# A change to a kernel

A Trainium2 kernel in raw Bass. Each change is traced through the code before it is run; then its result is given, and at the end why.

## The inputs

From the reference program:

~~~python
kernel_name = 'mk_seq_postln_d1_jaxref_r4_720aa2'
~~~

The reference program's inputs, by name, type and shape:

~~~text
L0_attn_x: float32 [8, 512, 256]
L0_attn_Wqkv: float32 [768, 256]
L0_attn_bqkv: float32 [768]
L0_attn_Wout: float32 [256, 256]
L0_attn_bout: float32 [256]
L0_attn_Wimp: float32 [1, 256]
L0_attn_bimp: float32 [1]
L0_attn_Walpha: float32 [16, 256]
L0_attn_balpha: float32 [16]
L0_attn_spike_threshold: float32 []
L0_attn_log_k: float32 [16]
L0_attn_qk_scale: float32 []
L0_ffn_ln1_g: float32 [256]
L0_ffn_ln1_b: float32 [256]
L0_ffn_ln2_g: float32 [256]
L0_ffn_ln2_b: float32 [256]
L0_ffn_Wq: float32 [256, 256]
L0_ffn_Wk: float32 [256, 256]
L0_ffn_Wv: float32 [256, 256]
L0_ffn_Wo: float32 [256, 256]
L0_ffn_Wg: float32 [256, 8]
L0_ffn_W1: float32 [8, 256, 1024]
L0_ffn_b1: float32 [8, 1024]
L0_ffn_W2: float32 [8, 1024, 256]
L0_ffn_b2: float32 [8, 256]
~~~

## The kernel

This version passes the check below. Parts that the changes do not touch are left out, as marked.

~~~python
from contextlib import ExitStack
from math import factorial, log
import concourse.bass as bass
from concourse import mybir
ALU = mybir.AluOpType
ACT = mybir.ActivationFunctionType
AX = mybir.AxisListType
F32 = mybir.dt.float32
F16 = mybir.dt.float16
BF16 = mybir.dt.bfloat16
P = 128
EPS = 1e-5
# ... lines 13 to 20 left out
def build(nc, a, out):
    x_d = a["L0_attn_x"]
    B, T, C = x_d.shape
    H = a["L0_attn_log_k"].shape[0]
    D = C // H
    E, _, F = a["L0_ffn_W1"].shape
    NT = T // P
    N = B * NT
# ... lines 29 to 31 left out
    G = 4
    NG = H // G
# ... lines 34 to 38 left out
    OFF = {3: 0, 2: 512, 0: 896, 1: 1024}
    SW = sum(W)
    REGIONS = [[3], [2, 0], [1]]
    assert D == 16 and NT == 4 and T == 512 and H == 16 and C == 256 and SW == 1280
# ... lines 43 to 49 left out
    PER_E = CH * F
    PIECE = F
# ... lines 52 to 55 left out
    with ExitStack() as top:
# ... lines 57 to 67 left out
        with ExitStack() as ctx:
            SUB = 4
            GROUPS = B * NG
            HEADS = B * H
            PERIOD = SUB * H
            STGS = 3
            NPT = 5
# ... lines 75 to 77 left out
            POS = {0: (0, 0), 1: (512, 0), 3: (896, 384), 2: (1024, 0)}
# ... lines 79 to 90 left out
            xT = sb(ctx, "xT", [P, CH, T])
# ... lines 92 to 101 left out
            QF = sb(ctx, "QFa", [P, 2, T])
            HI = sb(ctx, "HI", [P, 2, T], F16)
            LO = sb(ctx, "LO", [P, 2, T], F16)
            STG = sb(ctx, "STG", [P, STGS, 4, 2, T], F16)
# ... lines 106 to 108 left out
            PT = sb(ctx, "PTa", [P, NPT, SW])
            DG = sb(ctx, "DG", [P, 2, NT, P], F16)
            mn = sb(ctx, "mn", [P, 2, NT])
            yT = sb(ctx, "yTa", [P, T])
            Y = sb(ctx, "Y", [P, 2, NT, C])
            YT = xT
            rin = sb(ctx, "rin", [P, NT, G])
# ... lines 116 to 123 left out
            planes_d = nc.dram_tensor("planes_a_scratch", [2, 2, 4 * CH, P, T], F16, kind="Internal").ap()
            WL = PT[:, :, :].rearrange("p g w -> p (g w)")
# ... lines 126 to 137 left out
            with nc.Block() as block:
                @block.sync
# ... lines 140 to 144 left out
                @block.scalar
# ... lines 146 to 158 left out
                @block.gpsimd
# ... lines 160 to 179 left out
                @block.tensor
# ... lines 181 to 197 left out
                @block.vector
# ... lines 199 to 231 left out
            sq_ready = sem("sq_ready")
            reduced = sem("reduced")
            ea_ready = sem("ea_ready")
            qs_ready = sem("qs_ready")
            qe_ready = sem("qe_ready")
            stat_ready = sem("stat_ready")
            root_ready = sem("root_ready")
            space_ready = sem("space_ready")
            hy_ready = sem("hy_ready")
            hi_ready = sem("hi_ready")
            lo_ready = sem("lo_ready")
            pl_stored = [sem(f"pl_stored_a{i}") for i in range(2)]
            staged = [sem(f"stage_full{i}") for i in range(STGS)]
            m_full = sem("m_full")
            ln_ready = sem("ln_ready")
            clamped = sem("clamped")
            y_ready = sem("y_ready")
            z_ready = sem("z_ready_a")
            hyp_ready = sem("hyp_ready")
            se_full = sem("se_full")
            comb_ready = sem("comb_ready")
            dg_ready = sem("dg_ready")
            tp_full = sem("tp_full")
            p_ready = sem("p_ready")
            av_full = sem("av_full_a")
            yt_out = sem("yt_out_a")
            yr_full = sem("yr_full_a")
            yb_ready = sem("yb_ready")
            var_ready = sem("var_ready")
            sd_ready = sem("sd_ready")
# ... lines 262 to 271 stand in the diff
            def at_batch(n, offset):
                d = n - offset
                return d // PERIOD if d % PERIOD == 0 and 0 <= d // PERIOD < B else None
            def at_group(n, offset):
                d = n - offset
                return d // (SUB * G) if d % (SUB * G) == 0 and 0 <= d // (SUB * G) < GROUPS else None
            def at_norm(n, early, late):
                b = at_batch(n, late)
                if b is not None and b + 3 < B:
                    return b
                b = at_batch(n, early)
                return b if b is not None and b + 3 >= B else None
            nth = {}
            units = {}
            for n in range(BEGIN, END):
                for kind, i, offset in PIECES:
                    b = at_batch(n, offset)
                    if b is not None:
                        nth[kind, i, b] = len(nth)
                        if kind in UNIT:
                            units[kind, i, b] = len(units)
            assert len(nth) == B * len(PIECES)
            def pieces(n, delay, kinds):
                return [(kind, i, at_batch(n - delay, offset)) for kind, i, offset in PIECES
                        if kind in kinds and at_batch(n - delay, offset) is not None]
            with nc.Block() as block:
                @block.sync
                def _(sp):
                    for n in range(BEGIN, END):
                        b = at_batch(n, -80)
# ... lines 302 to 305 left out
                        b = at_batch(n, 90)
# ... lines 307 to 319 left out
                        g = at_group(n, -16)
                        if g is not None:
                            b, gg = g // NG, g % NG
                            if gg == 0:
                                for i in range(2):
                                    sp.wait_ge(pl_stored[i], 32 * 2 * CH * (b + 1))
                            if g >= STGS:
                                sp.wait_ge(se_full, G * NT * (g - STGS + 1))
                            rows = planes_d[b % 2].rearrange("l (o c) (q s r d) t -> l c q s r d o t", c=CH, q=2, s=2, r=2)
                            for s in range(2):
                                for par in range(2):
                                    dst = 64 * par
                                    hi, lo = rows[0, gg // 2, gg % 2, s, par], rows[1, gg // 2, gg % 2, s, par]
                                    sp.dma_start(STG[dst:dst + D, g % STGS, :, s, :], hi).then_inc(staged[g % STGS], 16)
                                    for qk in range(2):
                                        first, second = (hi, lo) if qk == 0 else (lo, hi)
                                        sp.dma_start(STG[dst + D:dst + 2 * D, g % STGS, qk:4:2, s, :],
                                                     first[:, qk:4:2]).then_inc(staged[g % STGS], 16)
                                        sp.dma_start(STG[dst + 2 * D:dst + 3 * D, g % STGS, qk:4:2, s, :],
                                                     second[:, qk:4:2]).then_inc(staged[g % STGS], 16)
                @block.gpsimd
                def _(pool):
                    for n in range(BEGIN, END):
                        s, t = n // SUB, n % SUB
                        h = s - 1
                        if t == 2 and 0 <= h < HEADS:
                            pool.wait_ge(clamped, h + 1)
                            if h >= NYZ:
                                pool.wait_ge(tp_full, 3 * (h - NYZ + 1))
                            pool.tensor_tensor(YZ[:, h % NYZ, :], XL[:, h % NXL, :], XL[:, h % NXL, :], ALU.mult).then_inc(y_ready, 1)
                        for kind, i, b in pieces(n, 2, "q"):
                            if i == 0 and b >= 1:
                                pool.wait_ge(pb_full, nth["h", 3, b - 1] + 1)
# ... lines 353 to 359 stand in the diff
                                pool.wait_ge(pb_full, nth["e", 1, b - 1] + 1)
                            for i in range(NT):
                                q3 = QK[:, i, :].rearrange("p (h d) -> p h d", d=D)
                                pool.tensor_tensor(QE[:, i, :].rearrange("p (h d) -> p h d", d=D), q3[:, 0:H, :],
# ... lines 364 to 370 stand in the diff
                                    q3 = QK[:, i, :].rearrange("p (h d) -> p h d", d=D)
                                    pool.tensor_tensor(HY[:, i, :, :], q3,
                                                       root[:, i, 0:2 * H].unsqueeze(2).broadcast_to([P, 2 * H, D]),
                                                       ALU.mult).then_inc(space_ready, 1)
                        for kind, i, b in pieces(n, 2, "keh"):
                            u = units[kind, i, b]
                            pool.wait_ge(pb_out, nth[kind, i, b] + 1)
                            if u >= 2:
                                pool.wait_ge(pl_stored[u % 2], 32 * (u // 2))
                            pool.tensor_copy(HI[:, u % 2, :], QF[:, u % 2, :]).then_inc(hi_ready, 1)
                            pool.wait_ge(hi_ready, u + 1)
                            pool.tensor_tensor(LO[:, u % 2, :], QF[:, u % 2, :], HI[:, u % 2, :], ALU.subtract).then_inc(lo_ready, 1)
                        b = at_batch(n, 100)
                        if b is not None:
                            pool.wait_ge(xr_loaded, 16 * (b + 1))
                            for i in range(NT):
                                pool.tensor_tensor(XR[:, i, :], XR[:, i, :], bout[:, :], ALU.add).then_inc(xr_ready, 1)
                        b = at_norm(n, 124, 153)
                        if b is not None:
                            pool.wait_ge(rn_ready, b + 1)
                            for i in range(NT):
                                pool.tensor_scalar(X[:, NT * b + i, :], Y[:, b % 2, i, :], rn[:, 0, i:i + 1], rn[:, 1, i:i + 1],
                                                   ALU.mult, ALU.add).then_inc(x_ready, 1)
                @block.scalar
                def _(act):
                    act.preload_act_table_set("natural_log_exp_and_others")
                    for n in range(BEGIN, END):
                        s, t = n // SUB, n % SUB
                        rooted = False
                        if t < 3 and 0 <= s < HEADS:
                            rc = 3 * s + t
                            if t == 0 and s >= NXL:
                                act.wait_ge(z_ready, s - NXL + 1)
                            at = OFF[REGIONS[t][0]]
                            w = sum(W[i] for i in REGIONS[t])
                            act.wait_ge(m_full, rc + 1)
                            act.activation(XL[:, s % NXL, at:at + w], mP[rc % 2][:, 0:w], ACT.Ln, scale=-LOG_GAIN).then_inc(ln_ready, 1)
                        h = s - 5
                        if t < 3 and 0 <= h < HEADS:
                            xc = 3 * h + t
                            if t == 0 and h >= NPT:
                                act.wait_ge(av_full, (h - NPT) // G + 1)
                            at, w = [(0, 512), (512, 512), (1024, 256)][t]
                            act.wait_ge(tp_full, xc + 1)
                            act.activation(PT[:, h % NPT, at:at + w], tP[xc % 2][:, 0:w], ACT.Exp, scale=-1.0).then_inc(p_ready, 1)
                        h = s - 2
                        if 0 <= h < HEADS:
                            i = NT - 1 - t
                            b, hh = h // H, h % H
                            if t == 0:
                                act.wait_ge(z_ready, h + 1)
# ... lines 422 to 428 stand in the diff
                                act.wait_ge(yr_full, g)
                            act.activation(yT[:, :], avP[:, :], ACT.Copy).then_inc(yt_out, 1)
                        for kind, i, b in pieces(n, 1, "xkehy"):
                            p = nth[kind, i, b]
                            act.wait_ge(pb_full, p + 1)
                            if kind == "x":
                                act.activation(xT[:, i, :], mis[:, :], ACT.Copy).then_inc(pb_out, 1)
                            elif kind == "y":
                                act.activation(YT[:, i, :], mis[:, :], ACT.Copy).then_inc(pb_out, 1)
                            else:
                                u = units[kind, i, b]
# ... lines 440 to 450 stand in the diff
                            rooted = True
                        b = at_norm(n, 121, 151)
                        if b is not None:
                            act.wait_ge(var_ready, b + 1)
                            act.activation(sd[:, 0, :], mv[:, :, 1], ACT.Sqrt, bias=epsc[:, :]).then_inc(sd_ready, 1)
                            rooted = True
                        if rooted:
                            act.preload_act_table_set("natural_log_exp_and_others")
                @block.tensor
                def _(pe):
                    def op(h, o, lo, hi):
                        j = h % G
                        depth = R3 + 1 if o >= 2 else R3
                        return STG[64 * (j % 2):64 * (j % 2) + depth, (h // G) % STGS, o, j // 2, lo:hi]
                    def value_rows(i, b, r):
                        for k in range(CH):
                            mm = pe.matmul(mis[:, r * C:(r + 1) * C], xT[:, k, (2 * i + r) * P:(2 * i + r + 1) * P],
                                           WT[:, k, QKW:QKW + C], start=(k == 0), stop=(k == CH - 1))
                        return mm
                    def output_rows(i, b, r):
                        for k in range(CH):
                            mm = pe.matmul(mis[:, r * C:(r + 1) * C], YT[:, k, (2 * i + r) * P:(2 * i + r + 1) * P],
                                           WOT[:, k, :], start=(k == 0), stop=(k == CH - 1))
                        return mm
                    for n in range(BEGIN, END):
                        s, t = n // SUB, n % SUB
                        h = s - 3
                        if 0 <= h < HEADS:
                            i = NT - 1 - t
# ... lines 480 to 485 left out
                        if t < 3 and 0 <= s < HEADS:
                            rc = 3 * s + t
                            if t == 0 and s % G == 0:
                                pe.wait_ge(staged[(s // G) % STGS], 320 * (s // G // STGS + 1))
                            if rc >= 2:
                                pe.wait_ge(ln_ready, rc - 1)
                            at = 0
                            for i in REGIONS[t]:
                                mm = pe.matmul(mP[rc % 2][:, at:at + W[i]], op(s, 2, i * P, (i + 1) * P), op(s, 3, 0, W[i]),
                                               start=True, stop=True)
                                at += W[i]
                            mm.then_inc(m_full, 1)
                        h = s - 5
                        if t < 3 and 0 <= h < HEADS:
                            xc = 3 * h + t
                            if t == 0:
                                pe.wait_ge(dg_ready, h + 1)
                            if xc >= 2:
                                pe.wait_ge(p_ready, xc - 1)
                            first = True
                            for k in ([0], [1, 3], [2])[t]:
                                at = POS[k][1]
                                for i in range(k, NT):
                                    pe.matmul(tP[xc % 2][:, at + (i - k) * P:at + (i - k + 1) * P],
                                              YZ[:, h % NYZ, OFF[i] + k * P:OFF[i] + (k + 1) * P], ident[:, :],
                                              is_transpose=True, start=first, stop=False)
                                    first = False
                            for k in ([0], [1, 3], [2])[t]:
                                at = POS[k][1]
                                mm = pe.matmul(tP[xc % 2][:, at:at + T - k * P], shiftc[:, :],
# ... lines 516 to 523 stand in the diff
                            if k == 0:
                                if g >= 1:
# ... lines 526 to 537 stand in the diff
                            pe.wait_ge(yt_out, g + 1)
                            for i in range(NT):
                                mm = pe.transpose(avP[:, i * P:(i + 1) * P], yT[:, i * P:(i + 1) * P], ident[:, :])
                            mm.then_inc(yr_full, 1)
                        for kind, i, b in pieces(n, 0, "xqakevhyw"):
                            p = nth[kind, i, b]
                            if p >= 1:
                                pe.wait_ge(pb_out, p)
                            if kind == "x":
                                pe.wait_ge(x_loaded, 16 * (b + 1))
                                for r in range(NT):
                                    mm = pe.transpose(mis[:, r * P:(r + 1) * P], XI[:, r, i * P:(i + 1) * P], ident[:, :])
                            elif kind == "q":
                                for k in range(CH):
                                    mm = pe.matmul(mis[:, :], xT[:, k, i * P:(i + 1) * P], WT[:, k, 0:QKW],
                                                   start=(k == 0), stop=(k == CH - 1))
                            elif kind == "a":
                                for r in range(NT):
                                    for k in range(CH):
                                        mm = pe.matmul(mis[:, 32 * r:32 * r + H + 1], xT[:, k, r * P:(r + 1) * P], WT[:, k, 3 * C:WCOL],
                                                       start=(k == 0), stop=(k == CH - 1))
                            elif kind == "v":
                                value_rows(i, b, 0)
                                continue
                            elif kind == "k":
                                for r in range(NT):
                                    mm = pe.transpose(mis[:, r * P:(r + 1) * P], QK[:, r, C + i * P:C + (i + 1) * P], ident[:, :])
                            elif kind == "e":
                                pe.wait_ge(qe_ready, NT * (b + 1))
                                for r in range(NT):
                                    mm = pe.transpose(mis[:, r * P:(r + 1) * P], QE[:, r, i * P:(i + 1) * P], ident[:, :])
                            elif kind == "h":
                                pe.wait_ge(hy_ready, b + 1)
                                for r in range(NT):
                                    hy = HY[:, r, :, :].rearrange("p h d -> p (h d)")
                                    mm = pe.transpose(mis[:, r * P:(r + 1) * P], hy[:, i * P:(i + 1) * P], ident[:, :])
                            elif kind == "y":
                                pe.wait_ge(yb_ready, NG * (b + 1))
                                for r in range(NT):
                                    mm = pe.transpose(mis[:, r * P:(r + 1) * P], Y[:, b % 2, r, i * P:(i + 1) * P], ident[:, :])
                            else:
                                output_rows(i, b, 0)
                                continue
                            mm.then_inc(pb_full, 1)
# ... lines 582 to 588 stand in the diff
                        step[0] += 1
                        ins.then_inc(dve_a, 1)
                        dve.wait_ge(dve_a, step[0])
                    SS, SQ0, A, MK, G1, R2, Q, F2 = (st[:, k, :] for k in (0, 1, 2, 3, 4, 5, 6, 7))
                    al = st[:, 8, 0:NT * (H + 1)].rearrange("p (i h) -> p i h", i=NT)
                    def by_tile(w):
                        return w.rearrange("p (i h) -> p i h", i=NT)
                    for n in range(BEGIN, END):
                        s, t = n // SUB, n % SUB
                        h = s - 2
                        if t == 0 and 0 <= h < HEADS:
                            dve.wait_ge(y_ready, h + 1)
                            dve.scalar_tensor_tensor(YZ[:, h % NYZ, :], YZ[:, h % NYZ, :], CUBIC_LIN, XL[:, h % NXL, :],
                                                     ALU.add, ALU.mult).then_inc(z_ready, 1)
                        h = s - 3
                        if 0 <= h < HEADS:
                            i = NT - 1 - t
                            tc = NT * h + t
                            if t == 0 and h >= 2:
                                dve.wait_ge(dg_ready, h - 1)
                            dve.wait_ge(hyp_ready, tc + 1)
                            dve.wait_ge(se_full, tc + 1)
                            w = YZ[:, h % NYZ, OFF[i]:OFF[i] + W[i]]
                            dve.tensor_tensor_reduce(out=w, in0=SeP[tc % 2][:, 0:W[i]], in1=w, scale=1.0, scalar=3e38,
                                                     op0=ALU.add, op1=ALU.min,
                                                     accum_out=mn[:, h % 2, i:i + 1]).then_inc(comb_ready, 1)
                            if t == NT - 1:
                                dve.wait_ge(comb_ready, tc + 1)
                                if h >= 2:
                                    dve.wait_ge(tp_full, 3 * (h - 1))
# ... lines 619 to 625 left out
                        g = at_group(n, SUB * 10 + 3)
                        if g is not None:
                            dve.wait_ge(yr_full, g + 1)
                            b, at = g // NG, G * (g % NG) * D
                            if g % NG == 0 and b >= 2:
                                dve.wait_ge(x_ready, NT * (b - 1))
                            av = avP[:, :].rearrange("p (i j d) -> p i j d", i=NT, j=G)
                            chain(dve.reciprocal(rin[:, :, :], av[:, :, :, D]))
                            chain(dve.tensor_tensor(rin[:, :, :], rin[:, :, :],
                                                    spk[:, b % 3, :].unsqueeze(2).broadcast_to([P, NT, G]), ALU.mult))
                            dve.tensor_tensor(Y[:, b % 2, :, at:at + G * D].rearrange("p i (j d) -> p i j d", d=D),
                                              av[:, :, :, 0:D], rin[:, :, :].unsqueeze(3).broadcast_to([P, NT, G, D]),
# ... lines 638 to 642 left out
                                    dve.wait_ge(space_ready, NT * b)
                                dve.tensor_tensor(QK[:, i, :], mis[:, :], bias[:, 0:QKW], ALU.add).then_inc(pb_out, 1)
                            elif kind == "a":
                                dve.tensor_tensor(AI[:, 0, :, :], mis[:, 0:32 * NT].rearrange("p (i c) -> p i c", i=NT)[:, :, 0:H + 1],
                                                  bias[:, 3 * C:WCOL].unsqueeze(1).broadcast_to([P, NT, H + 1]),
                                                  ALU.add).then_inc(pb_out, 1)
                            elif kind == "v":
                                if i == 0 and b >= 2:
                                    dve.wait_ge(av_full, NG * (b - 1))
                                for r in range(2):
                                    ins = dve.tensor_tensor(VS[:, b % 2, 2 * i + r, :, 0:D],
                                                            mis[:, r * C:(r + 1) * C].rearrange("p (h d) -> p h d", d=D),
                                                            bias[:, QKW:QKW + C].rearrange("p (h d) -> p h d", d=D), ALU.add)
                                ins.then_inc(pb_out, 1)
                            else:
                                if i == 0:
                                    dve.wait_ge(xr_ready, NT * (b + 1))
                                ins = dve.tensor_tensor(Y[:, b % 2, 2 * i:2 * i + 2, :].rearrange("p i c -> p (i c)"), mis[:, :],
                                                        XR[:, 2 * i:2 * i + 2, :].rearrange("p i c -> p (i c)"), ALU.add)
                                ins.then_inc(pb_out, 1)
                                dve.wait_ge(pb_out, nth[kind, i, b] + 1)
                                if i == 0 and b >= 1:
                                    dve.wait_ge(rn_ready, b)
                                for r in range(2 * i, 2 * i + 2):
                                    chain(dve.bn_stats(bst[:, r, :], Y[:, b % 2, r, :]))
                                    ins = dve.bn_aggr(mv[:, r, :], bst[:, r, :])
                                if i == 1:
                                    ins.then_inc(var_ready, 1)
                        for kind, i, b in pieces(n, 4, "q"):
# ... lines 672 to 678 stand in the diff
                            chain(dve.reciprocal(al, AI[:, 0, :, :]))
                            if b >= 1:
                                dve.wait_ge(qe_ready, NT * b)
# ... lines 682 to 688 stand in the diff
                            chain(dve.tensor_scalar(R2, G1, s2[:, 0:1], None, ALU.mult))
# ... lines 690 to 708 stand in the diff
                            chain(dve.tensor_copy(stat[:, :, 0:2 * H], by_tile(F2)))
# ... lines 710 to 716 stand in the diff
                            dve.tensor_copy(HY[:, :, H:2 * H, 0], root[:, :, 3 * H:4 * H]).then_inc(hy_ready, 1)
                            if b >= 2:
                                dve.wait_ge(hyp_ready, NT * H * (b - 1))
                            chain(dve.tensor_scalar(gsc[:, b % 2, 0, :, :], root[:, :, 4 * H:5 * H], CUBIC_GAIN, None, ALU.mult))
                            chain(dve.tensor_scalar(gsc[:, b % 2, 1, :, :], root[:, :, 4 * H:5 * H], CUBIC_BASE, None, ALU.mult))
                        b = at_norm(n, 122, 152)
                        if b is not None:
                            dve.wait_ge(sd_ready, b + 1)
                            if b >= 1:
                                dve.wait_ge(x_ready, NT * b)
                            chain(dve.reciprocal(rn[:, 0, :], sd[:, 0, :]))
                            dve.scalar_tensor_tensor(rn[:, 1, :], mv[:, :, 0], -1.0, rn[:, 0, :], ALU.mult, ALU.mult).then_inc(rn_ready, 1)
        LG = sb(top, "LG", [P, N, E])
        gcol = sb(top, "gcol", [P, 4, CH])
        with ExitStack() as ctx:
            NP = H // 2
            TP = 2 * NT
            PAIRS = B * NP
            GROUPS = B * NG
            TILES = PAIRS * TP
            LAG = 5 * TP
            AUG = R3 + 2
            SHIFT = 256.0
            RT = NT // 2
            WQ = sb(ctx, "WQ", [P, CH, 3 * C])
            WO = sb(ctx, "WO", [P, CH, C])
            WG = sb(ctx, "WG", [P, CH, E])
            XN = sb(ctx, "XN", [P, NT, C])
            hT = sb(ctx, "hT", [P, 2, CH, T])
            QF = sb(ctx, "QF", [P, 2 * CH, T])
            HI = sb(ctx, "HIb", [P, 2 * CH, T], F16)
            LO = sb(ctx, "LOb", [P, 2 * CH, T], F16)
            STG = sb(ctx, "STGb", [P, 2, 2, NP, T], F16)
            VS = sb(ctx, "VS", [P, 2, NT, H, 32])
            PT = sb(ctx, "PT", [P, 4, 2, NT, T])
# ... lines 752 to 754 left out
            yT = sb(ctx, "yT", [P, T])
            Y = sb(ctx, "Yb", [P, 2, NT, C])
            rin = sb(ctx, "rinb", [P, NT, G])
            YT = sb(ctx, "YTb", [P, CH, T])
# ... lines 759 to 768 left out
            planes_d = nc.dram_tensor("planes_scratch", [2, 2, 2 * CH, P, T], F16, kind="Internal").ap()
# ... lines 770 to 815 left out
            def at_batch(n, step, t):
                d = n - slot(step, t)
                b = d // (NP * TP)
                return b if d % (NP * TP) == 0 and 0 <= b < B else None
            def at_group(n, step, t):
                d = n - slot(step, t)
                g = d // (2 * TP)
                return g if d % (2 * TP) == 0 and 0 <= g < GROUPS else None
# ... lines 824 to 826 left out
            def piece_of(k):
                c, half = k // 2, k % 2
                e, at = c % E, (c % E) * PER_E + half * PIECE
                if c < E:
                    return a["L0_ffn_W1"][e].rearrange("(k p) f -> p k f", p=P)[:, half:half + 1, :], 0, at
                rows = FC // 2
                return a["L0_ffn_W2"][e].rearrange("(k p) c -> p k c", p=P)[:, rows * half:rows * (half + 1), :], 2, at
# ... lines 834 to 837 left out
            for n in range(BEGIN, END):
                for kind, i, step, t in USES:
                    b = at_batch(n, step, t)
# ... lines 841 to 843 left out
            with nc.Block() as block:
                @block.sync
                def _(sp):
# ... lines 847 to 855 left out
                    for n in range(BEGIN, END):
                        k = at_piece(n, 0)
                        if k is not None:
# ... lines 859 to 863 left out
                            w, plane, at = piece_of(k)
                            sp.dma_start(WST.rearrange("p (k c) -> p k c", c=w.shape[2]), w).then_inc(wst_loaded, 16)
                        k = at_piece(n, 10)
                        if k is not None:
                            w, plane, at = piece_of(k)
                            sp.wait_ge(w_low, k + 1)
                            sp.dma_start(wp_d[plane, :, at:at + PIECE], WHI).then_inc(w_stored, 16)
                            sp.dma_start(wp_d[plane + 1, :, at:at + PIECE], WLO).then_inc(w_stored, 16)
                        g = at_group(n, 2, 7)
# ... lines 873 to 883 left out
                        b = at_batch(n, -6, 0)
# ... lines 885 to 890 left out
                        for half in range(2):
                            b = at_batch(n, -5, 2 + 8 * half)
                            if b is None or b >= 2:
                                b = at_batch(n, -3, 3 + 2 * half)
                                b = None if b is None or b < 2 else b
                            if b is not None:
                                if half == 0:
# ... lines 898 to 900 left out
                                par = half
# ... lines 902 to 906 left out
                        b = at_batch(n, 21, 6)
# ... lines 908 to 910 left out
                        b = at_batch(n, 23, 4)
# ... lines 912 to 915 left out
                @block.gpsimd
                def _(pool):
# ... lines 918 to 923 left out
                    for n in range(BEGIN, END):
                        b = at_batch(n, -13, 0)
# ... lines 926 to 932 left out
                        for u in range(2 * CH):
                            b = at_batch(n, -8 + u // 2, 4 + 3 * (u % 2))
# ... lines 935 to 941 left out
                        for half in range(2):
                            b = at_batch(n, 20, 4 * half)
                            if b is not None:
                                rows = slice(RT * half, RT * (half + 1))
                                xr = X[:, NT * b + RT * half:NT * b + RT * (half + 1), :]
                                pool.wait_ge(bank_out, nth["w", half, b] + 1)
                                pool.tensor_tensor(X2[:, rows, :], X2[:, rows, :], xr, ALU.add).then_inc(x2_ready, 1)
                                pool.wait_ge(x2_ready, 2 * b + half + 1)
                                if half == 0 and b >= 1:
                                    pool.wait_ge(stored_x, 16 * b)
                                pool.tensor_tensor(RS[:, rows, :], X2[:, rows, :], xr, ALU.add).then_inc(rs_ready, 1)
                        b = at_batch(n, 22, 3)
# ... lines 954 to 959 left out
                @block.scalar
                def _(act):
                    act.wait_ge(b_loaded, 144)
                    act.wait_ge(b_set, 4)
                    for n in range(BEGIN, END):
# ... lines 965 to 971 left out
                        if 0 <= x < TILES:
# ... lines 973 to 976 left out
                            act.activation(PT[:, p % 4, par, kt, :], tP[x % 3][:, :], ACT.Exp).then_inc(exp_done, 1)
                        g = at_group(n, 8, 0)
# ... lines 979 to 983 left out
                        b = at_batch(n, -14, 1)
# ... lines 985 to 987 left out
                        b = at_batch(n, 22, 0)
# ... lines 989 to 991 left out
                        for kind, i, step, t in USES:
                            b = at_batch(n - 2, step, t)
# ... lines 994 to 1024 left out
                @block.tensor
                def _(pe):
# ... lines 1027 to 1032 left out
                    for n in range(BEGIN, END):
# ... lines 1034 to 1055 left out
                        g = at_group(n, 2, 6)
# ... lines 1057 to 1063 left out
                        for kt in range(NT):
                            g = at_group(n, 7, 2 * kt)
# ... lines 1066 to 1075 left out
                            for j in range(G):
                                mm = pe.matmul(avP[32 * j:32 * (j + 1), :], VS[:, b % 2, kt, G * (g % NG) + j, :],
                                               PT[:, (2 * g + j // 2) % 4, j % 2, kt, :], start=(kt == 0), stop=(kt == NT - 1))
                            if kt == NT - 1:
                                mm.then_inc(av_full, 1)
                        g = at_group(n, 8, 2)
# ... lines 1082 to 1086 left out
                        for kind, i, step, t in USES:
                            b = at_batch(n, step, t)
# ... lines 1089 to 1126 left out
                @block.vector
                def _(dve):
# ... lines 1129 to 1141 left out
                    for n in range(BEGIN, END):
# ... lines 1143 to 1155 left out
                        g = at_group(n, 2, 7)
# ... lines 1157 to 1163 left out
                        g = at_group(n, 8, 4)
                        if g is not None:
                            dve.wait_ge(yr_full, g + 1)
                            b, at = g // NG, G * (g % NG) * D
                            if g % NG == 0 and b >= 2:
                                dve.wait_ge(bank_full, nth["y", 1, b - 2] + 1)
                            av = avP[:, :].rearrange("p (i j d) -> p i j d", i=NT, j=G)
                            chain(dve.reciprocal(rin[:, :, :], av[:, :, :, D]))
                            dve.tensor_tensor(Y[:, b % 2, :, at:at + G * D].rearrange("p i (j d) -> p i j d", d=D), av[:, :, :, 0:D],
                                              rin[:, :, :].unsqueeze(3).broadcast_to([P, NT, G, D]), ALU.mult).then_inc(by_ready, 1)
                        for i in range(NT):
                            b = at_batch(n, -15, 2 * i)
# ... lines 1176 to 1179 left out
                        b = at_batch(n, -14, 3)
# ... lines 1181 to 1185 left out
                        for i in range(NT):
                            b = at_batch(n, 20 + i // 2, 4 * (i % 2) + (3 if i < 2 else 2))
# ... lines 1188 to 1192 left out
                        b = at_batch(n, 22, 2)
# ... lines 1194 to 1198 left out
        with ExitStack() as ctx:
# ... lines 1200 to 1226 left out
            at = [sum(counts[:n]) for n in range(9)]
            keys, tilen, rown, blkn, part, coln, spare, rise = [nums[:, at[n]:at[n + 1]] for n in range(8)]
# ... lines 1229 to 1299 left out
            with nc.Block() as block:
                @block.sync
# ... lines 1302 to 1325 left out
                @block.gpsimd
                def _(pool):
                    pool.memset(tri[:, :], 1.0).then_inc(cst, 1)
                    pool.memset(ones[:, :], 1.0).then_inc(cst, 1)
                    for n, (pattern, base, step) in enumerate([([[ROWS, KEYS]], 0, 0), ([[1, SLOTS]], 0, 0), ([[1, P]], 0, 0), ([[1, BLOCKS]], 0, 0),
                                                               ([[1, 1]], 0, 1), ([[1, COLS]], 1, 0), ([[P, BLOCKS]], COLS * P + P, 1), ([[-1, E]], E, 0)]):
                        pool.iota(intsc[:, at[n]:at[n + 1]], pattern=pattern, base=base, channel_multiplier=step).then_inc(cst, 1)
# ... lines 1333 to 1359 left out
                @block.scalar
                def _(act):
# ... lines 1362 to 1364 left out
                    for k in range(2):
                        half = slice(N * k, N * (k + 1))
                        act.wait_ge(blk_ready, k + 1)
                        act.activation(blkval[:, half, 0, :], blkhot[:, half, :], ACT.Copy, scale=part).then_inc(part_ready, 1)
# ... lines 1369 to 1411 left out
                @block.tensor
# ... lines 1413 to 1488 left out
                @block.vector
                def _(dve):
# ... lines 1491 to 1509 left out
                    def prefix(src, bufs, n, at):
                        d, turn = 1, 0
                        while d < n:
                            dst = bufs[turn]
                            chain(dve.tensor_copy(at(dst, 0, d), at(src, 0, d)))
                            chain(dve.tensor_tensor(at(dst, d, n), at(src, d, n), at(src, 0, n - d), ALU.add))
# ... lines 1516 to 1553 left out
                    def hot(out, numbers, width, at0, half):
                        return dve.tensor_tensor(out, numbers.unsqueeze(1).broadcast_to([P, N, width]),
                                                 pos[:, at0, half].unsqueeze(2).broadcast_to([P, N, width]), ALU.is_equal)
                    for k in range(2):
                        half = slice(N * k, N * (k + 1))
                        hot(blkhot[:, half, :], blkn, BLOCKS, 1, half).then_inc(blk_ready, 1)
                        hot(rowhot[:, half, :], rown, P, 2, half).then_inc(row_ready, 1)
                        dve.wait_ge(blk_ready, k + 1)
                        dve.tensor_tensor(blkval[:, half, 1, :], blkhot[:, half, :], coln[:, half].unsqueeze(2).broadcast_to([P, N, BLOCKS]),
# ... lines 1563 to 1637 left out
                    def offset(b):
# ... lines 1639 to 1641 left out
                    for b in range(B):
# ... lines 1643 to 1652 left out
                        if b >= 1:
                            offset(b - 1)
# ... lines 1655 to 1663 left out
                    offset(B - 1)
# ... lines 1665 to 1680 left out
~~~

## The check

Each version is built for the chip and then run in the instruction-level simulator with its race detector on. The run must end, and the outputs must be finite and agree with the reference within bounds. A version can fail by a data race, a semaphore race, a deadlock, NaN or inf, wrong values, a read of memory that it has not written, or a refusal by the build. The simulator fills memory that was never written with NaN and refuses most reads of bytes that still belong to an earlier tile.

## Change 1, to the kernel above

~~~diff
--- before.py
+++ after.py
@@ -262,10 +262,12 @@
             rn_ready = sem("rn_ready")
             x_ready = sem("x_ready")
             dve_a = sem("dve_a")
-            PIECES = [("x", 0, -72), ("x", 1, -69), ("q", 0, -66), ("q", 1, -63), ("q", 2, -60), ("q", 3, -57), ("a", 0, -54),
-                      ("k", 0, -51), ("k", 1, -48), ("e", 0, -45), ("e", 1, -42), ("v", 0, -39), ("v", 1, -36),
-                      ("h", 0, -33), ("h", 1, -30), ("h", 2, -27), ("h", 3, -24), ("y", 0, 107), ("y", 1, 110),
-                      ("w", 0, 113), ("w", 1, 116)]
+            PIECES = [("x", 0, -71), ("x", 1, -69), ("q", 0, -65), ("q", 1, -61), ("q", 2, -57), ("q", 3, -53), ("a", 0, -51),
+                      ("k", 0, -49), ("k", 1, -47), ("v", 0, -45), ("e", 0, -42), ("e", 1, -40), ("v", 1, -37),
+                      ("h", 0, -31), ("h", 1, -29), ("h", 2, -27), ("h", 3, -25), ("y", 0, 105), ("y", 1, 107),
+                      ("w", 0, 111), ("w", 1, 115)]
+            AV_STEPS = [(0, SUB * 8 + 3), (3, SUB * 9), (2, SUB * 9 + 1), (1, SUB * 9 + 2)]
+            AV_NEED = {0: 1, 1: 2, 3: 2, 2: 3}
             UNIT = {"e": 0, "k": CH, "h": 2 * CH}
             BEGIN = -84
             END = PERIOD * (B - 1) + 160
@@ -353,7 +355,7 @@
                             pool.wait_ge(pb_out, nth["q", i, b] + 1)
                             pool.tensor_tensor(SQ[:, i, :, :].rearrange("p h d -> p (h d)"), QK[:, i, :], QK[:, i, :],
                                                ALU.mult).then_inc(sq_ready, 1)
-                        b = at_batch(n, -48)
+                        b = at_batch(n, -46)
                         if b is not None:
                             pool.wait_ge(qs_ready, b + 1)
                             if b >= 1:
@@ -364,7 +366,7 @@
                                                    st[:, 9, i * H:(i + 1) * H].unsqueeze(2).broadcast_to([P, H, D]),
                                                    ALU.mult).then_inc(qe_ready, 1)
                         for half in range(2):
-                            b = at_batch(n, -39 + 2 * half)
+                            b = at_batch(n, -37 + 2 * half)
                             if b is not None:
                                 pool.wait_ge(root_ready, b + 1)
                                 for i in range(2 * half, 2 * half + 2):
@@ -422,7 +424,7 @@
                             w = YZ[:, h % NYZ, OFF[i]:OFF[i] + W[i]]
                             act.activation(w, w, ACT.Square, bias=gsc[:, b % 2, 1, i, hh:hh + 1],
                                            scale=gsc[:, b % 2, 0, i, hh:hh + 1]).then_inc(hyp_ready, 1)
-                        g = at_group(n, SUB * 10)
+                        g = at_group(n, SUB * 9 + 3)
                         if g is not None:
                             act.wait_ge(av_full, g + 1)
                             if g >= 1:
@@ -440,11 +442,11 @@
                                 if u >= 2:
                                     act.wait_ge(lo_ready, u - 1)
                                 act.activation(QF[:, u % 2, :], mis[:, :], ACT.Copy).then_inc(pb_out, 1)
-                        b = at_batch(n, -52)
+                        b = at_batch(n, -49)
                         if b is not None:
                             act.wait_ge(pb_out, nth["a", 0, b] + 1)
                             act.activation(AI[:, 1, :, :], AI[:, 0, :, :], ACT.Exp, scale=-1.0).then_inc(ea_ready, 1)
-                        b = at_batch(n, -41)
+                        b = at_batch(n, -39)
                         if b is not None:
                             act.wait_ge(stat_ready, b + 1)
                             act.activation(root[:, :, :], stat[:, :, :], ACT.Sqrt).then_inc(root_ready, 1)
@@ -516,8 +518,8 @@
                                                DG[:, h % 2, k:NT, :].rearrange("p i q -> p (i q)"), start=False,
                                                stop=(k == (0, 3, 2)[t]))
                             mm.then_inc(tp_full, 1)
-                        for k in range(NT):
-                            g = at_group(n, SUB * 9 + k)
+                        for k, offset in AV_STEPS:
+                            g = at_group(n, offset)
                             if g is None:
                                 continue
                             b = g // NG
@@ -526,12 +528,12 @@
                                     pe.wait_ge(yb_ready, g)
                                 if g % NG == 0:
                                     pe.wait_ge(pb_out, nth["v", 1, b] + 1)
-                                pe.wait_ge(p_ready, 3 * G * (g + 1))
+                            pe.wait_ge(p_ready, 3 * G * (g + 1) - 3 + AV_NEED[k])
                             for j in range(G):
                                 at = POS[k][0]
                                 mm = pe.matmul(avP[32 * j:32 * (j + 1), k * P:T], VS[:, b % 2, k, G * (g % NG) + j, :],
-                                               PT[:, (G * g + j) % NPT, at:at + T - k * P], start=(k == 0), stop=(k == NT - 1))
-                            if k == NT - 1:
+                                               PT[:, (G * g + j) % NPT, at:at + T - k * P], start=(k == 0), stop=(k == AV_STEPS[-1][0]))
+                            if k == AV_STEPS[-1][0]:
                                 mm.then_inc(av_full, 1)
                         g = at_group(n, SUB * 10 + 2)
                         if g is not None:
@@ -582,7 +584,7 @@
                         for kind, i, b in pieces(n, 1, "vw"):
                             mm = value_rows(i, b, 1) if kind == "v" else output_rows(i, b, 1)
                             mm.then_inc(pb_full, 1)
-                @block.vector
+                block.vector
                 def _(dve):
                     step = [0]
                     def chain(ins):
@@ -672,7 +674,7 @@
                             dve.wait_ge(sq_ready, NT * b + i + 1)
                             chain(dve.tensor_reduce(SS[:, 2 * H * i:2 * H * (i + 1)], SQ[:, i, :, :], AX.X, ALU.add))
                             chain(dve.tensor_copy(SQ0[:, 2 * H * i:2 * H * (i + 1)], SQ[:, i, :, 0]))
-                        b = at_batch(n, -51)
+                        b = at_batch(n, -48)
                         if b is not None:
                             dve.wait_ge(ea_ready, b + 1)
                             chain(dve.tensor_scalar(AI[:, 0, :, :], AI[:, 1, :, :], 1.0, None, ALU.add))
@@ -682,7 +684,7 @@
                             dve.tensor_scalar(st[:, 9, 0:NT * H].rearrange("p (i h) -> p i h", i=NT), al[:, :, 0:H],
                                               0.25, -0.25, ALU.mult, ALU.add).then_inc(qs_ready, 1)
                             chain(dve.tensor_scalar(spk[:, b % 3, :], al[:, :, H], thr[:, 0:1], None, ALU.is_gt))
-                        b = at_batch(n, -50)
+                        b = at_batch(n, -47)
                         if b is not None:
                             chain(dve.tensor_scalar(A, SS, 1e-24, None, ALU.max))
                             chain(dve.reciprocal(G1, A))
@@ -690,19 +692,19 @@
                             chain(dve.scalar_tensor_tensor(A, SQ0, -2.0, SS, ALU.mult, ALU.add))
                             chain(dve.tensor_tensor(G1, A, R2, ALU.mult))
                             chain(dve.tensor_scalar(MK, G1, 1e-8, None, ALU.max))
-                        b = at_batch(n, -48)
+                        b = at_batch(n, -45)
                         if b is not None:
                             chain(dve.tensor_scalar(Q, MK, SINH[7], None, ALU.mult))
                             for k in range(6, 0, -1):
                                 chain(dve.scalar_tensor_tensor(Q, Q, SINH[k], MK, ALU.add, ALU.mult))
-                        b = at_batch(n, -46)
+                        b = at_batch(n, -43)
                         if b is not None:
                             chain(dve.tensor_scalar(G1, Q, 1.0, None, ALU.add))
                             chain(dve.tensor_tensor(A, G1, G1, ALU.mult))
                             chain(dve.tensor_tensor(F2, A, R2, ALU.mult))
                             chain(dve.tensor_tensor(Q, SS, SQ0, ALU.subtract))
                             chain(dve.tensor_tensor(A, Q, F2, ALU.mult))
-                        b = at_batch(n, -44)
+                        b = at_batch(n, -41)
                         if b is not None:
                             if b >= 1:
                                 dve.wait_ge(root_ready, b)
@@ -710,7 +712,7 @@
                             chain(dve.tensor_scalar(stat[:, :, 2 * H:4 * H], by_tile(A), 1.0, None, ALU.add))
                             dve.tensor_tensor(stat[:, :, 4 * H:5 * H], al[:, :, 0:H],
                                               rcurv[:, :].unsqueeze(1).broadcast_to([P, NT, H]), ALU.mult).then_inc(stat_ready, 1)
-                        b = at_batch(n, -35)
+                        b = at_batch(n, -33)
                         if b is not None:
                             dve.wait_ge(space_ready, NT * (b + 1))
                             chain(dve.tensor_scalar(HY[:, :, 0:H, 0], root[:, :, 2 * H:3 * H], -1.0, None, ALU.mult))
~~~

### Trace

1. Hunks in order.
- PIECES gets new offsets, and `v 0` now precedes `e 0`. This touches the `mis` bank order, `nth`, `pb_full` and `pb_out`. New names are `AV_STEPS` and `AV_NEED`.
- Pool: the QE step moves from -48 to -46, and the HY halves from -39 and -37 to -37 and -35.
- ScalarE: the yT copy moves from offset 40 to 39, Exp of AI from -52 to -49, and Sqrt of `stat` from -41 to -39.
- TensorE: the AV loop runs in order 0, 3, 2, 1 at offsets 35, 36, 37, 38. It waits on `p_ready` at every step, and `stop` and `av_full` sit on k=1.
- VectorE: `@block.vector` becomes `block.vector`. The steps at -51, -50, -48, -46, -44 and -35 move to -48, -47, -45, -43, -41 and -33.

2. New piece offsets. For b=0, `nth` begins x0=0, x1=1, q0=2, q1=3, q2=4, q3=5, a0=6, k0=7, k1=8, v0=9, e0=10. Could two pieces share one `mis` step, or could a two-step `v`/`w` collide with its neighbour? With PERIOD = 4*16 = 64, the early offsets reduce modulo 64 to 57, 59, 63, 3, 7, 11, 13, 15, 17, 19, 22, 24, 27, 33, 35, 37, 39. The late ones reduce to 41, 43, 47, 51. All are distinct, and each `v`/`w` second half (20, 28, 48, 52) is a free step. The `p >= 1` wait on `pb_out` keeps one piece in `mis` at a time.

3. AV order. Which exponential part feeds each k? The Exp for t=0 writes PT columns 0..511, t=1 writes 512..1023, and t=2 writes 1024..1279. POS puts k=0 at 0 (512 wide), k=1 at 512 (384 wide), k=3 at 896 (128 wide), and k=2 at 1024 (256 wide). The needs are therefore 1, 2, 2, 3, equal to `AV_NEED`. For g=0 the waits are `12 - 3 + need`: 10 for k=0, 11 for k=3, 12 for k=2, 11 for k=1. Head 3 reaches `p_ready` 10, 11 and 12 at n = 32, 33, 34, so the steps at 35 to 38 come after their data in program terms as well.

4. PSUM accumulation in `avP`. k=0 has `start=True` over columns 0..511, and the later ks add to subranges k*P..511. The Trainium skill's PSUM page says a matmul without the first flag adds where the bit is set. k=0 set every column, so order 3, 2, 1 sums the same terms. The closing flag on k=1 pairs with `mm.then_inc(av_full, 1)` on the last matmul issued.

5. PT slot reuse. Head 4g+5 would overwrite the slot of head 4g, since NPT is 5. Its Exp waits `av_full >= (h - NPT)//G + 1` = g+1, which now rises after k=1 at offset 38, while that Exp sits at n = 16g+40. Head 4g+4 uses the fifth slot. No cycle appears here: TensorE reaches 38 before needing anything of head 4g+5 at t=0. The yT copy at 39 still waits for `av_full >= g+1`.

6. VectorE decorator. Every other engine body in the block is introduced as `@block.sync`, `@block.gpsimd`, `@block.scalar` or `@block.tensor`. The changed line is a bare expression `block.vector`, followed by an undecorated `def _(dve):`. The expression looks the registrar up and discards it. The function is bound to the name `_` and no printed line calls it. Could a later line register it? The next printed statement at outer level is `LG = sb(top, "LG", [P, N, E])`, so none does. VectorE thus receives no instruction of this block, and all of its increments are gone, among them the QK, AI, VS and Y parts of `pb_out`, plus `qs_ready`, `stat_ready`, `hy_ready`, `z_ready`, `comb_ready`, `dg_ready`, `yb_ready`, `var_ready`, `rn_ready`.

7. First trips by hand, b=0.
- n=-71: TensorE transposes x0 and raises `pb_full` to 1. At n=-70 ScalarE copies to xT and raises `pb_out` to 1.
- n=-69: x1 waits `pb_out >= 1`, then `pb_full` is 2. At n=-68 ScalarE raises `pb_out` to 2.
- n=-65: q0 has p=2, waits `pb_out >= 2`, is satisfied, and `pb_full` becomes 3.
- The evacuation of q0 is `dve.tensor_tensor(QK[:, i, :], mis[:, :], bias[:, 0:QKW], ALU.add).then_inc(pb_out, 1)`, which lies inside the unregistered function. `pb_out` stays at 2.
- n=-61: q1 has p=3, and `pe.wait_ge(pb_out, p)` asks for 3. TensorE stops.

8. Could another engine supply the third `pb_out`? ScalarE increments only for kinds "xkehy". Before its next such piece, k0, its program has `act.wait_ge(pb_out, nth["a", 0, b] + 1)` = 7 at n=-49, so it stops there. Pool at n=-63 waits `pb_out >= nth["q", 0, 0] + 1` = 3 and stops. SP at group 0 (n=-16) needs `pl_stored`, which depends on Pool's planes, so the staged loads never start. Its lines 302 to 319 are left out, but the printed increments of `pb_out` belong to ScalarE and VectorE alone. No engine can advance.

9. Does some earlier failure come first? The instructions that do run are those of x0, x1 and q0. They read XI after `x_loaded`, xT after `pb_out` 2, and WT, which is filled as before. QK, the first buffer left unwritten by VectorE, is read by Pool only behind the wait for 3, and by TensorE's k piece behind p=7. Unwritten data is never reached. A block without a body for some engine is an ordinary form, so the missing body gives no ground for a refusal.

10. The moved VectorE offsets (-48, -47, -45, -43, -41, -33) are moot, since none of them is emitted. New names `AV_STEPS` and `AV_NEED` are defined before the block that uses them, after `SUB`, so they resolve.

11. Weighing. Retimed pieces and the reordered AV accumulation hold in the printed lines. The removed decorator is certain on every schedule: `pb_out` stops at 2 while TensorE and Pool want 3 and ScalarE wants 7. The forecast is a deadlock early in the first batch of this block, before any wrong or unwritten value is consumed.

Verdict before the run: it deadlocks (chance of passing: 2 in 100).

### Result

The version deadlocked.

~~~text
DeadlockException: Deadlock detected!
simulate(): machine quiescent with 55 timeline(s) still parked — deadlock:
  core 0 I-1124: parked on SemWait { wait: SyncWait { sync_type: semaphore, id: 114, ant_name: Some("pb_out"), wait_mode: sem_ge_imm, wait_value: Some(3), wait_reg: None }, receive_overhead_ns: 35 }
  core 0 I-11405: parked on SemWait { wait: SyncWait { sync_type: semaphore, id: 97, ant_name: Some("barrier_Pool_Activation_PE_DVE_SP_release"), wait_mode: sem_ge_imm, wait_value: Some(1), wait_reg: None }, receive_overhead_ns: 11 }
  core 0 I-192: parked on SemWait { wait: SyncWait { sync_type: semaphore, id: 125, ant_name: Some("lo_ready"), wait_mode: sem_ge_imm, wait_value: Some(1), wait_reg: None }, receive_overhead_ns: 0 }
  core 0 I-2074: parked on SemWait { wait: SyncWait { sync_type: semaphore, id: 114, ant_name: Some("pb_out"), wait_mode: sem_ge_imm, wait_value: Some(7), wait_reg: None }, receive_overhead_ns: 8 }
[cut]
~~~

## Trying a fix

Steps 6 to 8 found this fault: `pb_out` stays at 2, so the parked waits for 3 (I-1124) and 7 (I-2074) in the cut message never pass. The repair must register the VectorE body again, by restoring the decorator at `block.vector`.

~~~diff
--- before.py
+++ after.py
@@ -585,5 +585,5 @@
                             mm = value_rows(i, b, 1) if kind == "v" else output_rows(i, b, 1)
                             mm.then_inc(pb_full, 1)
-                block.vector
+                @block.vector
                 def _(dve):
                     step = [0]
~~~

VectorE again raises `pb_out` after q0, so TensorE and Pool get 3 and ScalarE gets 7. The retimed schedule now runs for the first time. Its tightest printed spot is v0 at offset -45, whose evacuation waits for `av_full` 4*(b-1), raised at 64b-42. TensorE reaches that step's AV before its e0 wait on `pb_out`, so no cycle appears. Left-out waits are the remaining risk, and a pass is expected. Chance of passing: 92 in 100.

The patched version passed the check.

The pass confirms that the missing registration was the whole failure. The patch cures the fault: VectorE's instructions and increments are emitted again. It gives up nothing of the retiming or the AV order, and the patched version was not run on a chip. The run does not show that the forecast's spot at v0 is the tightest one. The forecast left out that this wait on `av_full` applies only for `b >= 2`.

## Why change 1 failed

The deciding rule comes from the code: a wait needs an increment that some engine executes. Before the change, `@block.vector` handed the body to the block, so VectorE's increment after q0 stood between the increments for x1 and the wait of q1. A chip would hang as well (not run): the Trainium skill's page "Debugging Trainium Hangs" lists unsatisfiable semaphore waits as a cause of hangs.

The trace in hindsight. The trace's forecast was right, and steps 6 and 7 decided it. Step 8 placed SP's obstacle at `pl_stored` for group 0; the message shows a wait on `lo_ready` for 1, likely an earlier SP wait in left-out lines. Step 9's remark that a block may lack an engine's body rested on no printed line; the version did build and reach the simulator, which settles it. The patched version keeps the new offsets and AV order and passed, which bears out the outcome of steps 2 to 5 in the simulator.

To carry over. When a diff touches the line that registers an engine's body with a block, check that the decorator is still applied. If it is not, and nothing else registers the body, take the semaphores that the body increments and compare how far the remaining increments raise them with the counts that the waits ask for.
